# A change to a kernel

A Trainium2 kernel in raw Bass. Each change is traced through the code before it is run; then its result is given, and at the end why.

## The inputs

The reference program's inputs, by name, type and shape:

~~~text
x: float32 [32, 128, 128]
cond_256: float32 [32, 32]
cond_64: float32 [32, 64]
L0_cond_input_basis: float32 [32, 128]
L0_cond_mode_to_rank: float32 [32, 64]
L0_cond_output_basis: float32 [64, 128]
L0_attn_W_q: float32 [128, 128]
L0_attn_W_k: float32 [128, 128]
L0_attn_W_v: float32 [128, 128]
L0_attn_W_o: float32 [128, 128]
L0_attn_gn_weight: float32 [128]
L0_attn_gn_bias: float32 [128]
L0_cond2_rms_w: float32 [128]
L0_cond2_wg_W: float32 [128, 8]
L0_cond2_wg_b: float32 [8]
L0_cond2_gg_W: float32 [32, 8]
L0_cond2_gg_b: float32 [8]
L0_cond2_W1: float32 [8, 128, 256]
L0_cond2_b1: float32 [8, 256]
L0_cond2_W2: float32 [8, 256, 256]
L0_cond2_b2: float32 [8, 256]
L0_cond2_W3: float32 [8, 256, 128]
L0_cond2_b3: float32 [8, 128]
L0_ffn_w_gate: float32 [8, 128]
L0_ffn_W1: float32 [8, 128, 512]
L0_ffn_b1: float32 [8, 512]
L0_ffn_W2: float32 [8, 512, 128]
L0_ffn_b2: float32 [8, 128]
L1_cond_Wqkv: float32 [384, 128]
L1_cond_bqkv: float32 [384]
L1_cond_Wout: float32 [128, 128]
L1_cond_bout: float32 [128]
L1_cond_Wc1: float32 [128, 160]
L1_cond_bc1: float32 [128]
L1_cond_Wc2: float32 [16, 128]
L1_cond_bc2: float32 [16]
L1_cond_We1: float32 [128, 32]
L1_cond_be1: float32 [128]
L1_cond_We2: float32 [128, 128]
L1_cond_be2: float32 [128]
L1_cond_ln_g: float32 [128]
L1_cond_ln_b: float32 [128]
L1_attn_Wq: float32 [128, 1024]
L1_attn_Wk: float32 [128, 1024]
L1_attn_Wv: float32 [128, 1024]
L1_attn_Wb: float32 [128, 8]
L1_attn_Wa: float32 [128, 8]
L1_attn_A_log: float32 [8]
L1_attn_dt_bias: float32 [8]
L1_attn_Wg: float32 [128, 1024]
L1_attn_o_norm_w: float32 [128]
L1_attn_Wo: float32 [1024, 128]
L1_attn_W_fc: float32 [128, 512]
L1_attn_W_proj: float32 [512, 128]
L1_cond2_q_right: float32 [4, 32]
L1_cond2_spectral_gate: float32 [1, 1, 1, 32]
L1_ffn_W_in: float32 [128, 512]
L1_ffn_b_in: float32 [512]
L1_ffn_W_out: float32 [512, 128]
L1_ffn_b_out: float32 [128]
~~~

## The kernel

This version passes the check below. Parts that the changes do not touch are left out, as marked.

~~~python
from contextlib import ExitStack
import concourse.bass as bass
import numpy as np
from concourse import mybir
B = 32
T = 128
D = 128
GB = 4
GROUPS = B // GB
GT = GB * T
NE = 8
HALVES = 2
# ... lines 13 to 21 left out
class Chain:
    def __init__(self, eng, sem):
        self.eng, self.sem, self.base, self.n = eng, sem, 0, 0
    def turn(self, it, per_turn, before=0):
        self.base, self.n = it * per_turn + before, 0
# ... lines 27 to 37 left out
    def sb(self, name, shape, dt=F32):
        return self.ctx.enter_context(self.nc.sbuf_tensor(f"{self.stage}_{name}", shape, dt))
# ... lines 40 to 86 left out
        last = nc.vector.max(g["t8"][:, b, :], c["e"][:, n * GB + b, :])
# ... lines 88 to 91 left out
        last = nc.vector.match_replace(g["rest"][:, b, :], g["t8"][:, b, :], c["e"][:, n * GB + b, :], 2.0)
# ... lines 93 to 163 left out
def pair_weights(nc, ch, c, one, total):
# ... lines 165 to 167 left out
    ch.link(nc.vector.reciprocal(total[:], total[:]))
# ... lines 169 to 173 left out
def mixing_basis(nc, w, c, dram, start_loads):
    K, R = 32, 64
    with ExitStack() as ctx:
# ... lines 177 to 200 left out
        with nc.Block() as block:
# ... lines 202 to 211 left out
            def _(act):
# ... lines 213 to 216 left out
                nc.scalar.activation(qs[:], row_ps[:, 0, :], ACT.Sqrt).then_inc(roots, 1)
# ... lines 218 to 232 left out
            def _(dve):
# ... lines 234 to 247 left out
                before = ch.n
                def eliminate(turn):
# ... lines 250 to 254 left out
                    ch.link(nc.vector.reciprocal(rp[:], row_ps[:, 0, col[0]]))
# ... lines 256 to 261 left out
                    ch.link(nc.vector.reciprocal(rp[:], row1[:, col[1]]))
                    ch.link(nc.vector.scalar_tensor_tensor(fac[:], cols[:, col[1]], -1.0, rp[:], ALU.mult, ALU.mult))
                    ch.link(nc.vector.scalar_tensor_tensor(a[:], row1[:], fac[:], a[:], ALU.mult, ALU.add))
                with dve.Fori(0, R // 4) as pair:
                    ch.turn(pair, 2 * LINKS, before)
                    for k in range(2):
                        eliminate(pair * 2 + k)
                ch.turn(0, 0, before + R // 2 * LINKS)
                nc.vector.tensor_tensor(diag[:, 0, :], w["ident"][0:R, 0:R], cols[0:R, :], ALU.mult).then_inc(picked, 1)
                dve.wait_ge(roots, 1)
                ch.link(nc.vector.reciprocal(qs[:], qs[:]))
# ... lines 273 to 279 left out
def retention(nc, w, c, dram, landed):
# ... lines 281 to 283 left out
    with ExitStack() as ctx:
# ... lines 285 to 306 left out
        minus_half = m.sb("minus_half", [128, GB])
# ... lines 308 to 314 left out
        (primed, proj_made, proj_kept, hid_made, hid_kept, q_made, q_kept, k_made, k_kept, v_made, v_kept, qm_made,
         s_made, p_made, raw_kept, p3_made, y_made, means, mean_made, spreads, var_made, affine, yn_kept, o_made, x1_kept, sq_kept, turned,
         gn_var, gn_root, gate_seen, late_seen, rms_var, rms_root, chain, pool_chain) = (m.sem(s) for s in (
             "primed", "proj_made", "proj_kept", "hid_made", "hid_kept", "q_made", "q_kept", "k_made", "k_kept",
# ... lines 319 to 326 left out
        with nc.Block() as block:
# ... lines 328 to 333 left out
            def _(pool):
# ... lines 335 to 340 left out
                def norm_root(n):
                    pool.wait_ge(gn_var, n + 1)
                    nc.gpsimd.tensor_tensor(scale[:], scale[:], minus_half[:], ALU.pow).then_inc(gn_root, 1)
                def gate_root(n):
                    pool.wait_ge(rms_var, n + 1)
                    nc.gpsimd.tensor_tensor(rms[:], rms[:], minus_half[:], ALU.pow).then_inc(rms_root, 1)
                ch.link(nc.gpsimd.memset(minus_half[:], -0.5))
# ... lines 348 to 366 left out
            def _(pe):
# ... lines 368 to 377 left out
                def project_q(v):
                    pe.wait_ge(hid_kept, v + 1)
                    nc.tensor.matmul(xa[:], c["obw"][:, 0:D], hid[:], start=True, stop=True).then_inc(q_made, 1)
# ... lines 381 to 541 left out
            def _(dve):
# ... lines 543 to 553 left out
                def keep_q(v):
                    dve.wait_ge(q_made, v + 1)
# ... lines 556 to 679 left out
def tiles_first(nc, m, w, c, dram, E2, loaded_2):
# ... lines 681 to 698 left out
    turned, x_kept, staged, h1_made, h1_kept, h2_made, h2_kept, y_made, y_kept = (
        m.sem(s) for s in ("turned", "x_kept", "staged", "h1_made", "h1_kept", "h2_made", "h2_kept", "y_made", "y_kept"))
# ... lines 701 to 714 left out
    def tensor(pe):
        def turn(t):
            pe.wait_ge(gathered[t % XR], 16 * (t // XR + 1))
            if t >= 2:
                pe.wait_ge(x_kept, t - 1)
# ... lines 720 to 722 left out
        def first_layer(t):
            pe.wait_ge(x_kept, t + 1)
# ... lines 725 to 773 left out
    def vector(dve):
# ... lines 775 to 780 left out
        def keep_x(t):
# ... lines 782 to 784 left out
            nc.vector.tensor_copy(xT[:, t % 2, :], xT_ps[t % 2][:, 0:SLOTS]).then_inc(x_kept, 1)
# ... lines 786 to 811 left out
def field_basis(nc, m, w, c, dram, banks):
# ... lines 813 to 827 left out
    first, r_kept, fp_made, var, root, normed, turned, turn_kept, logits, peak, exps, fa, stored, chain = (
        m.sem("f_" + s) for s in ("first", "r_kept", "fp_made", "var", "root", "normed", "turned", "turn_kept",
# ... lines 830 to 844 left out
    def scalar(act):
        nc.scalar.activation(c["expA"][:], w["Alog"][:], ACT.Exp)
        act.wait_ge(var, 1)
        nc.scalar.activation(rstd[:], rstd[:], ACT.Sqrt).then_inc(root, 1)
        act.wait_ge(peak, 1)
        nc.scalar.activation(e[:], fa_ps[:], ACT.Exp, bias=mx[:], accum_out=z[:]).then_inc(exps, 1)
    def vector(dve):
# ... lines 852 to 862 left out
        dve.wait_ge(root, 1)
        ch.link(nc.vector.reciprocal(rstd[:], rstd[:]))
# ... lines 865 to 873 left out
        ch.link(nc.vector.reciprocal(z[:], z[:]))
# ... lines 875 to 1003 left out
def tiles_second(nc, m, w, c, dram):
# ... lines 1005 to 1020 left out
    turned, x_kept, staged, h_made, h_kept, y_made, y_kept = (
        m.sem(s) for s in ("turned", "x_kept", "staged", "h_made", "h_kept", "y_made", "y_kept"))
# ... lines 1023 to 1033 left out
    def tensor(pe):
        def turn(t):
            pe.wait_ge(gathered[t % XR], 16 * (t // XR + 1))
            if t >= 2:
                pe.wait_ge(x_kept, t - 1)
# ... lines 1039 to 1041 left out
        def first_layer(t):
            pe.wait_ge(x_kept, t + 1)
# ... lines 1044 to 1072 left out
    def vector(dve):
# ... lines 1074 to 1079 left out
        def keep_x(t):
# ... lines 1081 to 1083 left out
            nc.vector.tensor_copy(xT[:, t % 2, :], xT_ps[t % 2][:, 0:SLOTS]).then_inc(x_kept, 1)
# ... lines 1085 to 1107 left out
def combine_second(nc, m, w, c, dram, turn_ps, stored, YS):
# ... lines 1109 to 1115 left out
    weighed, mixed, turned, x_kept, padded, primed = (m.sem("mix_" + s) for s in ("weighed", "mixed", "turned", "x_kept", "padded", "primed"))
    def sync(sp):
# ... lines 1118 to 1123 left out
        for u in range(GROUPS):
            if u + YR < GROUPS:
                load_results(sp, u + YR, yt, YR, loaded, mixed, dram["y2"])
            sp.wait_ge(x_kept, u + 1)
# ... lines 1128 to 1131 left out
    def tensor(pe):
        for u in range(GROUPS):
            pe.wait_ge(mixed, u + 1)
            if u >= 2:
                pe.wait_ge(x_kept, u - 1)
# ... lines 1137 to 1139 left out
    def vector(dve):
# ... lines 1141 to 1144 left out
        def residual(u):
# ... lines 1146 to 1148 left out
            nc.vector.tensor_tensor(x2T[:, u % 2, :], turn_ps[u % 2], c["x1T"][:, u, :], ALU.add).then_inc(x_kept, 1)
# ... lines 1150 to 1181 left out
def field_attention(nc, w, c, dram):
# ... lines 1183 to 1185 left out
    with ExitStack() as ctx:
# ... lines 1187 to 1230 left out
        names = ("primed q_made q_kept k_made k_kept km_made v_made v_kept vm_made c1_kept t_made t_kept z_made z_kept z_exp coh_kept "
                 "s_made peak exps rz_made fe_made f_made f_kept turned pt_kept y_made y_kept o_made a_kept sq_kept ms_made "
                 "ba_kept r_made dg_made rt_made h_kept scaled z_sized ba_exp one_kept ln_kept g_kept al_exp al_turned al_out "
                 "fa_in vf_made yv_made xsum_kept a_stored h_stored be_stored al_stored chain rooting").split()
# ... lines 1235 to 1239 left out
        with nc.Block() as block:
# ... lines 1241 to 1275 left out
            def _(pool):
# ... lines 1277 to 1307 left out
                def root(u):
                    pool.wait_ge(s["ba_kept"], u + 1)
                    nc.gpsimd.tensor_tensor(r[:], ms[:], half_power[:], ALU.pow).then_inc(s["r_made"], 1)
                    pool.wait_ge(s["r_made"], u + 1)
                    nc.gpsimd.tensor_tensor(dg[:], w["ident"][:].unsqueeze(1).to_broadcast([128, GB, T]),
                                            r[:].unsqueeze(2).to_broadcast([128, GB, T]), ALU.mult).then_inc(s["dg_made"], 1)
# ... lines 1314 to 1320 left out
                with pool.Fori(0, TURNS) as it:
                    for half in range(2):
# ... lines 1323 to 1332 left out
                        root(u)
# ... lines 1334 to 1337 left out
                root(GROUPS)
            @block.tensor
            def _(pe):
                def project_q(vv, h, load, kept):
# ... lines 1342 to 1344 left out
                    nc.tensor.matmul(xa[:], w["WqT1"][:], xT[:, h, :], start=True, stop=True).then_inc(s["q_made"], 1)
# ... lines 1346 to 1477 left out
            def _(act):
                def keep_q(vv, h):
                    act.wait_ge(s["q_made"], vv + 1)
# ... lines 1481 to 1544 left out
            def _(dve):
# ... lines 1546 to 1561 left out
                def coherence(u, h):
# ... lines 1563 to 1565 left out
                    nc.vector.reciprocal(coh[:, h, :, :], coh[:, h, :, :]).then_inc(s["coh_kept"], 1)
# ... lines 1567 to 1569 left out
                def norm_before(n, slot):
                    dve.wait_ge(s["exps"], n * HQ + EXPS0)
                    dve.wait_ge(s["fe_made"], n - 1 + FE0)
                    nc.vector.reciprocal(rz[:, slot, :], zs[:, slot, :]).then_inc(s["rz_made"], 1)
# ... lines 1574 to 1600 left out
                def alpha_one():
# ... lines 1602 to 1604 left out
                    ch.link(nc.vector.reciprocal(beta[:, 0:GROUPS, :, :], beta[:, 0:GROUPS, :, :]))
# ... lines 1606 to 1628 left out
                before = ch.n
                LINKS = 2
                with dve.Fori(0, TURNS) as it:
                    ch.turn(it, 2 * LINKS, before)
# ... lines 1633 to 1663 left out
                ch.turn(0, 0, before + GROUPS * LINKS)
# ... lines 1665 to 1673 left out
def delta_rule(nc, w, dram, x3, late, start_late, late_in):
    H, HH = 8, 4
    BL, NB = 32, 4
    AHEAD = RING = 8
# ... lines 1678 to 1680 left out
    ROW_TURNS = B // RING
# ... lines 1682 to 1687 left out
    with ExitStack() as ctx:
# ... lines 1689 to 1694 left out
        ball = m.sb("ball", [128, GROUPS + 1, GB * H])
        bt = m.sb("bt", [128, H])
        kq = x3[:].rearrange("p g t -> p (g t)").rearrange("p (a h t) -> p a h t", a=2, h=H)
        sq = late[:, 0:2 * H * T].rearrange("p (h t) -> p h t", h=H)
        eye = m.sb("eye", [128, H, T])
        minus = m.sb("minus", [128, 1])
        nrow = m.sb("nrow", [128, 2 * T])
        arg = m.sb("arg", [128, 2 * H])
        rt = m.sb("rt", [128, 2 * H])
        qe = m.sb("qe", [128, RING, H])
        qn = m.sb("qn", [128, H])
        kn = m.sb("kn", [128, RING, H])
        ck = m.sb("ck", [128, H])
        dc = m.sb("dc", [128, 2, H, T])
        la = m.sb("la", [128, RING, H, 2 * T])
        ll = m.sb("ll", [128, BL, BL])
        dd = m.sb("dd", [128, BL, BL])
        prod = m.sb("prod", [128, BL * BL // 4])
        di = m.sb("di", [128, 2, GB * H, T])
        ct = m.sb("ct", [128, H, T])
        ad = m.sb("ad", [128, H, T])
        sv = m.sb("sv", [128, H, T])
        gw = m.sb("gw", [128, H, T])
# ... lines 1718 to 1723 stand in the diff
        qsq = m.sb("qsq", [128, B + 4])
        qn2 = m.sb("qn2", [128, 2])
        qc = m.sb("qc", [128, 2, 4])
        wsc = m.sb("wsc", [128, 2, HT])
        x_ps = [m.ps(f"xp{i}", [128, HH, 2 * T]) for i in range(2)]
        z_ps = [m.ps(f"zp{i}", [128, HH, T]) for i in range(2)]
        n_ps = m.ps("np", [128, GT])
        w_ps = m.ps("wp", [128, HH, T])
        k_rows, k_cols, q_cols = n_ps[:, 0:2 * T], n_ps[:, 256:256 + H], n_ps[:, 256 + H:256 + 2 * H]
        ring2 = lambda name: [m.sem(f"{name}{i}") for i in range(2)]
        hk_in, hv_in, at_in, al_in, x_stored, lanes_out, inv_in = (ring2(n) for n in (
            "hk_in", "hv_in", "at_in", "al_in", "x_stored", "lanes_out", "inv_in"))
        names = ("beta_in ll_in pre_made pre_kept pre_root inv_out primed folded kq_made kq_kept sq_kept n_made nrow_kept ncol_made ck_made kkq_made la_kept "
# ... lines 1737 to 1743 stand in the diff
                self.n, self.two, self.four = t * RING + k, t * (RING // 2) + k // 2, t * (RING // GB) + k // GB
                self.half, self.pair, self.b, self.slot = k % 2, k // GB % 2, k % GB, k % RING
                self.group = bass.ds(self.four + 1, 1)
                self.group_v = bass.ds((t + 1) * (RING // GB) + (k // GB - 1), 1)
        def turns(eng, step, begin=lambda t: None):
            with eng.Fori(0, ROW_TURNS - 1) as t:
                begin(t)
                for k in range(RING):
                    step(t, k)
            begin(ROW_TURNS - 1)
            for k in range(RING):
                step(ROW_TURNS - 1, k)
        def looped(t):
            return not isinstance(t, int)
        heads = [slice(i * HH, (i + 1) * HH) for i in range(2)]
        def group_of(t, k):
            return None if looped(t) or k == 0 else k - 1
# ... lines 1761 to 1766 stand in the diff
            def _(sp):
                def load_tokens(buf, src, r, sem):
                    sp.dma_start(buf[:, r.half, :], dram[src][r.group_v if buf is hv else r.group, :, r.b * T:(r.b + 1) * T].squeeze(0)).then_inc(sem[r.half], 16)
                def load_alpha(r):
                    sp.dma_start(al[:, r.half, :], dram["alpha"][r.group, r.b * H:(r.b + 1) * H, :].rearrange("u h t -> u (h t)")
                                 .to_broadcast([128, H * T])).then_inc(al_in[r.half], 16)
                def store_lanes(p):
                    sp.wait_ge(s["la_kept"], p.n * 2 + 2)
                    for g in range(NB):
                        sp.dma_start(dram["lanes"][p.pair, g, p.b * H:(p.b + 1) * H, :, :].rearrange("h j i -> j h i"),
                                     la[g * BL:(g + 1) * BL, p.slot, :, g * BL:(g + 1) * BL]).then_inc(lanes_out[p.half], 16)
                def load_lanes(p, before):
                    for half in range(2):
                        sp.wait_ge(lanes_out[half], p.four * 128 + 128)
                    if before:
                        sp.wait_ge(s["dd_made"], p.four)
                    sp.dma_start(ll[:].rearrange("p j i -> p (j i)"),
                                 dram["lanes"][p.pair, :, :, :, :].rearrange("g h j i -> (g h) (j i)")).then_inc(s["ll_in"], 16)
                def move_inverses(p):
                    sp.wait_ge(s["dd_made"], p.four + 1)
                    sp.dma_start(dram["inverses"][p.pair, :, :, :, :].rearrange("g h i j -> (g h) (i j)"),
                                 dd[:].rearrange("p i j -> p (i j)")).then_inc(s["inv_out"], 16)
                    sp.wait_ge(s["inv_out"], p.four * 16 + 16)
# ... lines 1790 to 1792 left out
                def store_x(r):
                    sp.wait_ge(s["x_kept"], r.n + 2)
# ... lines 1795 to 1801 left out
                def step(t, k):
                    r = Row(t, k)
                    load_tokens(aT, "aT", r, at_in)
                    if not looped(t) and k == 0:
# ... lines 1806 to 1809 left out
                    if looped(t):
                        sp.wait_ge(s["la_kept"], r.n * 2 + 2 * AHEAD)
                        load_alpha(Row(t, k + AHEAD + 1))
                    if k % GB == GB - 1 and (looped(t) or k + 1 < RING):
                        move_inverses(Row(t, k + 1))
                    if looped(t):
                        sp.wait_ge(s["n_made"], r.n + AHEAD + 1)
                        load_tokens(hk, "hT", Row(t, k + AHEAD + 2), hk_in)
                    store_x(Row(t, k - 1))
                    if looped(t) or k + 2 < RING:
                        sp.wait_ge(s["g_made"], r.n * 2 + 2)
                        load_tokens(hv, "hT", Row(t, k + 2), hv_in)
                    if looped(t):
                        p = Row(t, k + AHEAD)
# ... lines 1824 to 1827 left out
                for k in range(2):
                    load_tokens(hk, "hT", Row(0, k), hk_in)
                    load_alpha(Row(0, k))
                for k in range(2):
                    load_tokens(hv, "hT", Row(0, k), hv_in)
                load_tokens(aT, "aT", Row(0, -1), at_in)
# ... lines 1834 to 1836 left out
                for k in range(AHEAD):
                    sp.wait_ge(s["n_made"], k + 1)
                    load_tokens(hk, "hT", Row(0, k + 2), hk_in)
                    store_lanes(Row(0, k))
                    if k + 2 <= AHEAD:
                        load_alpha(Row(0, k + 2))
                    if k == GB - 1:
                        load_lanes(Row(0, k), False)
                move_inverses(Row(0, 0))
                load_lanes(Row(0, RING - 1), True)
                turns(sp, step)
                store_x(Row(ROW_TURNS - 1, RING - 1))
# ... lines 1849 to 1853 left out
            def _(pe):
# ... lines 1855 to 1877 left out
                def norms(p, before=True):
                    pe.wait_ge(s["sq_kept"], p.n + 1)
                    if before:
# ... lines 1881 to 1905 left out
                    pe.wait_ge(s["og_kept"], r.n * 2 + i + 1)
                    nc.tensor.matmul(z_ps[i][:].rearrange("p h t -> p (h t)"), hv[:, r.half, :], w["dWv"][:, i * GT:(i + 1) * GT],
                                     start=True, stop=True).then_inc(s["v_made"], 1)
                def solve(r, wave):
                    if wave == 0:
                        pe.wait_ge(s["c_kept"], r.n * 2 + 1)
                        pe.wait_ge(s["g_kept"], r.n * 2 + 1)
                        pe.wait_ge(s["low_made"], r.n + 1)
                    else:
                        pe.wait_ge(s["z_kept"], r.n * SOLVED[-1] + SOLVED[wave])
                    if wave == PAIRS // 2:
                        pe.wait_ge(s["c_kept"], r.n * 2 + 2)
                        pe.wait_ge(s["g_kept"], r.n * 2 + 2)
                        pe.wait_ge(s["high_made"], r.n + 1)
                    for j in range(2):
                        for pair, g in pieces(wave):
                            h = 2 * pair + j
                            last = nc.tensor.matmul(z_ps[h // HH][g * BL:(g + 1) * BL, h % HH, :], ct[:, h, g * BL:(g + 1) * BL], sv[:, h, :],
                                                    start=True, stop=True)
                    last.then_inc(s["z_made"], 1)
                def attend(r, i):
                    pe.wait_ge(s["z_kept"], r.n * SOLVED[-1] + (SOLVED[-1] if i else SOLVED[WAVES - PAIRS // 2 - 1] + 1))
                    pe.wait_ge(s["ad_kept"], r.n * 2 + i + 1)
                    for j, h in enumerate(range(i * HH, (i + 1) * HH)):
                        last = nc.tensor.matmul(z_ps[i][:, j, :], ad[:, h, :], sv[:, h, :], start=True, stop=True)
                    last.then_inc(s["o_made"], 1)
                def turn_output(r, i):
                    pe.wait_ge(s["o_done"], r.n * 2 + i + 3)
                    if i == 1:
                        pe.wait_ge(s["ot_kept"], r.n * 2 + 3)
                    for j, h in enumerate(range(i * HH, (i + 1) * HH)):
                        last = nc.tensor.transpose(w_ps[:, j, :], og[:, h, :], w["ident"][:])
                    last.then_inc(s["ot_made"], 1)
                def output(r, some):
                    if some.start == 0:
                        pe.wait_ge(s["ot_kept"], r.n * 2 + 4)
                    for h in some:
                        last = nc.tensor.matmul(w_ps[:, 0, :], w["dWo"][:, h, :], oT[:, h, :], start=(h == 0), stop=(h == H - 1))
                    if some.stop == H:
                        last.then_inc(s["wo_made"], 1)
                def feed(r, g, j):
                    if j == 0:
                        pe.wait_ge(late_in, LATE)
                        pe.wait_ge(s["mlp_in"], g * 32 + 32)
                    if j % 2 == 0:
                        pe.wait_ge(s["ad_kept"], r.n * 2 + j // 2 + 1)
                    nc.tensor.matmul(fc_ps[j], w["Wfc"][:, j * D:(j + 1) * D], slot(g)[0], start=True, stop=True).then_inc(s["fc_made"], 1)
                def mean_square(g):
                    pe.wait_ge(s["msq_kept"], g + 1)
                    nc.tensor.matmul(n_ps[:], w["mean"][:], slot(g)[2], start=True, stop=True).then_inc(s["mm_made"], 1)
                def project_back(g):
                    pe.wait_ge(s["rl_kept"], g * HT + HT)
                    if g == 0:
# ... lines 1959 to 1964 left out
                def turn_quaternions():
                    pe.wait_ge(s["sides_made"], 1)
                    pe.wait_ge(s["mm_read"], 3)
                    nc.tensor.matmul(n_ps[:, 0:D], side[:, 0, :], side[:, 1, :], start=True, stop=True).then_inc(s["rot_made"], 1)
                def turn_weights():
                    pe.wait_ge(s["win_made"], 1)
# ... lines 1971 to 1973 left out
                    last.then_inc(s["win_turned"], 1)
                def step(t, k):
                    r, q, p, before, g = Row(t, k), Row(t, k + AHEAD), Row(t, k + AHEAD + 1), Row(t, k - 1), group_of(t, k)
                    if r.b == 0:
                        pe.wait_ge(inv_in[r.pair], (t + 1) * 16 * NB)
                    for i in range(2):
                        if looped(t) or k == 0:
                            pe.wait_ge(s["sq_kept"], r.n + AHEAD + 1)
                        else:
                            pe.wait_ge(s["ad_kept"], (r.n - 1) * 2 + i + 1)
                            if g is not None and g > 0:
                                pe.wait_ge(s["y_kept" if i else "rl_kept"], g if i else g * HT)
                        invert(r, i)
                    if looped(t):
                        norm_columns(q)
                    for i in range(2):
                        project_v(r, i)
                    if looped(t):
                        for i in range(2):
                            pe.wait_ge(s["ad_kept"], r.n * 2 + i + 1)
                            key_products(q, i)
                    for i in range(2):
                        project_gate(r, i)
                    for wave in range(WAVES):
                        solve(r, wave)
                        if looped(t) and wave < len(FILL) - 1:
                            project_kq(p, range(FILL[wave], FILL[wave + 1]))
                        if g is not None and wave in FED:
                            feed(r, g, FED.index(wave))
                        if wave == 1:
                            turn_output(before, 0)
                        if wave == 3:
                            turn_output(before, 1)
                        if wave == 4:
                            output(before, range(0, 2))
                    if g is not None:
                        if g == 3:
                            pe.wait_ge(s["rot_kept"], 1)
                        if g == 5:
                            pe.wait_ge(s["win_kept"], 1)
                        if g > 0:
                            pe.wait_ge(s["mm_read"], g)
                        mean_square(g)
                    for i in range(2):
                        attend(r, i)
                    output(before, range(2, H))
                    if g is not None:
                        project_back(g)
                    if g == 2:
                        turn_quaternions()
                    if g == 4:
                        turn_weights()
                    if looped(t):
                        norms(p)
                project_ahead(Row(0, 0))
                for k in range(AHEAD + 1):
                    p = Row(0, k)
                    norms(p, k > 0)
                    if k < AHEAD:
                        project_ahead(Row(0, k + 1))
                        norm_columns(p)
                        for i in range(2):
                            if k:
                                pe.wait_ge(s["la_kept"], 2 * k + i - 1)
                            key_products(p, i)
                pe.wait_ge(s["la_kept"], 2 * AHEAD)
                pe.wait_ge(s["pre_kept"], 4 * AHEAD + 4)
                pe.wait_ge(s["primed"], 1)
                pe.wait_ge(s["folded"], 1)
                turns(pe, step)
                last = Row(ROW_TURNS - 1, RING - 1)
                for i in range(2):
                    turn_output(last, i)
                output(last, range(H))
            @block.scalar
            def _(act):
                def square(p):
                    nc.scalar.activation(sq[:], kq[:, p.half, :, :], ACT.Square).then_inc(s["sq_kept"], 1)
                def keep_ahead(p):
                    for i in range(4):
                        act.wait_ge(s["pre_made"], p.n * 4 + i + 1)
                        nc.scalar.activation(kq[:, p.half, 2 * i:2 * i + 2, :].rearrange("p h t -> p (h t)"),
                                             z_ps[i % 2][:].rearrange("p h t -> p (h t)"), ACT.Silu).then_inc(s["pre_kept"], 1)
                    act.wait_ge(s["pre_kept"], p.n * 4 + 4)
                    square(p)
                def keep_kq(p, i):
                    act.wait_ge(s["kq_made"], (p.n - AHEAD - 1) * 2 + i + 1)
                    nc.scalar.activation(kq[:, p.half, heads[i], :], x_ps[i][:], ACT.Silu).then_inc(s["kq_kept"], 1)
                def keep_v(r):
                    for i in range(2):
                        act.wait_ge(s["v_made"], r.n * 2 + i + 1)
                        nc.scalar.activation(sv[:, heads[i], :], z_ps[i][:], ACT.Silu).then_inc(s["v_kept"], 1)
# ... lines 2066 to 2073 stand in the diff
                            last = nc.scalar.activation(og[:, h, :], og[:, h, :], ACT.Identity, scale=rt[:, H + h:H + h + 1])
                        last.then_inc(s["o_done"], 1)
                def scale_v(r):
                    act.wait_ge(s["v_kept"], r.n * 2 + 2)
                    for h in range(HH, H):
                        last = nc.scalar.activation(sv[:, h, :], sv[:, h, :], ACT.Identity, scale=kn[:, r.slot, h:h + 1])
                    last.then_inc(s["high_made"], 1)
                def square_group(g):
                    act.wait_ge(s["mlp_in"], g * 32 + 32)
                    nc.scalar.activation(slot(g)[2], slot(g)[0], ACT.Square).then_inc(s["msq_kept"], 1)
                def keep_fed(g, j):
                    if g == 0 and j == 0:
                        act.wait_ge(s["la_kept"], 2 * B)
                        act.wait_ge(al_in[0], 16 * (B // 2 + 1))
                    elif g > 1 and j == 0:
                        act.wait_ge(s["f2_made"], (g - 1) * HT)
                    act.wait_ge(s["fc_made"], g * HT + j + 1)
                    if g == 1:
                        act.wait_ge(s["f2_first"], j + 1)
                    nc.scalar.activation(rl[:, j, :], fc_ps[j], ACT.Relu).then_inc(s["rl_kept"], 1)
                    if g == 0:
                        act.wait_ge(s["rl_kept"], j + 1)
                        nc.scalar.activation(f2[:, j, :], rl[:, j, :], ACT.Square).then_inc(s["f2_first"], 1)
                def square_output(r, i):
                    act.wait_ge(s["o_made"], r.n * 2 + i + 1)
                    for j in range(HH):
                        last = nc.scalar.activation(ad[:, i * HH + j, :], z_ps[i][:, j, :], ACT.Square, scale=T ** -0.5,
                                                    accum_out=ms[:, i * HH + j:i * HH + j + 1])
# ... lines 2102 to 2108 stand in the diff
                    keep_v(r)
                    for i in range(2):
                        act.wait_ge(s["g_made"], r.n * 2 + i + 1)
                        nc.scalar.activation(gw[:, heads[i], :], z_ps[i][:], ACT.Silu).then_inc(s["g_kept"], 1)
                    scale_v(r)
                    if g is not None:
                        square_group(g)
                        keep_fed(g, 0)
                    turn_kept(before, 0)
                    if looped(t):
                        keep_kq(p, 0)
                    if g is not None:
                        keep_fed(g, 1)
                        keep_fed(g, 2)
                    turn_kept(before, 1)
                    if g is not None:
                        keep_fed(g, 3)
                    if looped(t):
                        keep_kq(p, 1)
                        act.wait_ge(s["kq_kept"], (p.n - AHEAD - 1) * 2 + 2)
# ... lines 2129 to 2136 stand in the diff
                for k in range(AHEAD + 1):
                    keep_ahead(Row(0, k))
                act.wait_ge(s["ck_made"], AHEAD)
# ... lines 2140 to 2146 stand in the diff
            def _(pool):
                ch = Chain(pool, s["inverting"])
                def inverses(p, before):
                    if before:
                        pool.wait_ge(s["inv_out"], p.four * 16)
                    pool.wait_ge(s["ll_in"], p.four * 16 + 16)
                    ch.link(nc.gpsimd.tensor_tensor(dd[:], ll[:].rearrange("p j i -> p i j"), minus[:].unsqueeze(2).to_broadcast([128, BL, BL]), ALU.mult))
                    ch.link(nc.gpsimd.tensor_tensor(dd[:].rearrange("p i j -> p (i j)")[:, 0:BL * BL:BL + 1], w["ones"][:, 0:BL], w["ones"][:, 0:BL], ALU.mult))
                    for a in range(1, BL - 1):
                        below = BL - 1 - a
                        pr = prod[:, 0:below * a].rearrange("p (i j) -> p i j", j=a)
                        ch.link(nc.gpsimd.tensor_tensor(pr, ll[:, a, a + 1:].unsqueeze(2).to_broadcast([128, below, a]),
                                                        dd[:, a, 0:a].unsqueeze(1).to_broadcast([128, below, a]), ALU.mult))
                        last = nc.gpsimd.tensor_tensor(dd[:, a + 1:, 0:a], dd[:, a + 1:, 0:a], pr, ALU.subtract)
                        if a < BL - 2:
                            ch.link(last)
                        else:
                            last.then_inc(s["dd_made"], 1)
                def add_group(g):
                    pool.wait_ge(s["mlp_in"], g * 32 + 32)
                    nc.gpsimd.tensor_tensor(slot(g)[1], slot(g)[1], slot(g)[0], ALU.add).then_inc(s["xs_made"], 1)
                def square_hidden(g):
                    pool.wait_ge(s["y_made"], g)
# ... lines 2170 to 2175 stand in the diff
                nc.gpsimd.memset(og[:], 0.0).then_inc(s["primed"], 1)
                start = ch.n
                inverses(Row(0, 0), False)
                before = ch.n
                each = before - start
                with pool.Fori(0, ROW_TURNS - 1) as t:
                    ch.turn(t, 2 * each, before)
                    for k in (GB, 2 * GB):
                        inverses(Row(t, k), True)
                ch.turn(0, 0, before + each * 2 * (ROW_TURNS - 1))
                inverses(Row(ROW_TURNS - 1, GB), True)
                add_group(0)
# ... lines 2188 to 2193 stand in the diff
                def keep_rows(p):
                    ch.link(nc.vector.tensor_scalar(bt[:], ball[:].rearrange("p g h -> p (g h)")[:, bass.ds(p.n * H, H)], 0.0, None, ALU.add))
                    dve.wait_ge(s["n_made"], p.n + 1)
                    nc.vector.tensor_copy(nrow[:], k_rows).then_inc(s["nrow_kept"], 1)
                def keep_columns(p, squares, eps_q):
                    dve.wait_ge(s["ncol_made"], p.n + 1)
                    ch.link(nc.vector.tensor_scalar(squares, k_cols, EPS, None, ALU.add))
                    nc.vector.tensor_scalar(eps_q, q_cols, EPS, EPS * T, ALU.add, ALU.mult)
                    ch.link(nc.vector.reciprocal(ck[:], squares))
                    nc.vector.tensor_tensor(ck[:], ck[:], bt[:], ALU.mult).then_inc(s["ck_made"], 1)
                def decays(p):
                    dve.wait_ge(al_in[p.half], p.two * 16 + 16)
                    dcf = dc[:, p.half, :, :].rearrange("p h t -> p (h t)")
                    ch.link(nc.vector.tensor_tensor_scan(dcf, al[:, p.half, :], eye[:].rearrange("p h t -> p (h t)"), 0.0, ALU.mult, ALU.add))
                def keep_la(p, i):
                    dve.wait_ge(s["ck_made"], p.n + 1)
                    dve.wait_ge(s["kkq_made"], p.n * 2 + i + 1)
                    by_kind = lambda ap: ap.rearrange("p (a t) -> p a t", t=T)
                    for j, h in enumerate(range(i * HH, (i + 1) * HH)):
                        last = nc.vector.scalar_tensor_tensor(by_kind(la[:, p.slot, h, :]), by_kind(x_ps[i][:, j, :]), ck[:, h:h + 1],
                                                              dc[:, p.half, h, :].unsqueeze(1).to_broadcast([128, 2, T]), ALU.mult, ALU.mult)
                    last.then_inc(s["la_kept"], 1)
                def scale_v(r):
                    dve.wait_ge(s["v_kept"], r.n * 2 + 1)
                    nc.vector.tensor_tensor(sv[:, heads[0], :], sv[:, heads[0], :], kn[:, r.slot, heads[0]].unsqueeze(2).to_broadcast([128, HH, T]),
# ... lines 2219 to 2226 left out
                def residual(r):
# ... lines 2228 to 2230 left out
                    nc.vector.tensor_tensor(xo[:, r.half, :], aT[:, r.half, :], w_ps[:, 0, :], ALU.add).then_inc(s["x_kept"], 1)
                def inverse_mean_square(g):
# ... lines 2233 to 2235 left out
                    nc.vector.reciprocal(slot(g)[3], slot(g)[3]).then_inc(s["r2_made"], 1)
# ... lines 2237 to 2243 left out
                def quaternions():
# ... lines 2245 to 2249 left out
                    nc.vector.tensor_scalar(qn2[:], qn2[:], TINY, None, ALU.add).then_inc(s["q_made"], 1)
# ... lines 2251 to 2253 left out
                def sides():
                    dve.wait_ge(s["q_root"], 1)
                    ch.link(nc.vector.reciprocal(qn2[:], qn2[:]))
# ... lines 2257 to 2260 left out
                    last.then_inc(s["sides_made"], 1)
                def keep_rotation():
                    dve.wait_ge(s["rot_made"], 1)
                    nc.vector.tensor_copy(w["rotT"][:], n_ps[:, 0:D]).then_inc(s["rot_kept"], 1)
                def scales(i, name):
                    ch.link(nc.vector.tensor_reduce(wsc[:, i, :], w[name], AX.X, ALU.max, apply_absolute_value=True))
                    ch.link(nc.vector.tensor_scalar(wsc[:, i, :], wsc[:, i, :], TINY, None, ALU.max))
                    ch.link(nc.vector.reciprocal(wsc[:, i, :], wsc[:, i, :]))
# ... lines 2269 to 2274 left out
                def input_weights():
                    nc.vector.tensor_copy(w["in_scale"][:], wsc[:, 0, :])
                    integers(0, "WinT").then_inc(s["win_made"], 1)
                def keep_input_weights():
                    dve.wait_ge(s["win_turned"], 1)
                    nc.vector.tensor_copy(w["win"][:].rearrange("p j h -> p (j h)"), n_ps[:]).then_inc(s["win_kept"], 1)
                def output_weights():
                    ch.link(integers(1, "Wout2"))
                    ch.link(nc.vector.reciprocal(wsc[:, 1, :], wsc[:, 1, :]))
# ... lines 2284 to 2297 left out
                        keep_input_weights()
                    if g == 6:
                        output_weights()
                def step(t, k):
                    r, q, before, g = Row(t, k), Row(t, k + AHEAD), Row(t, k - 1), group_of(t, k)
                    if looped(t):
                        keep_rows(q)
                    for i in range(2):
                        dve.wait_ge(s["ca_made"], r.n * 2 + i + 1)
                        nc.vector.tensor_tensor(ct[:, heads[i], :], x_ps[i][:, :, 0:T],
                                                w["offblock"][:].unsqueeze(1).to_broadcast([128, HH, T]), ALU.mult).then_inc(s["c_kept"], 1)
                    if looped(t):
                        keep_columns(q, arg[:, 0:H], qn[:])
                        decays(q)
                        keep_la(q, 0)
                    if g is not None:
                        prepare(g)
                    scale_v(r)
                    if looped(t):
                        keep_la(q, 1)
                    for wave in range(WAVES):
                        solve(r, wave)
                    if g is not None:
                        inverse_mean_square(g)
# ... lines 2322 to 2336 stand in the diff
                nc.vector.memset(rt[:], 1.0).then_inc(s["rs_made"], 1)
                ch.link(nc.vector.tensor_copy(eye[:], w["ident"][:].unsqueeze(1).to_broadcast([128, H, T])))
                nc.vector.tensor_scalar(w["dWo"][:], w["dWo"][:], w["onw"][:], None, ALU.mult).then_inc(s["folded"], 1)
                dve.sem_inc(s["og_kept"], 2)
                dve.wait_ge(s["beta_in"], 16)
                for k in range(AHEAD):
                    p = Row(0, k)
                    decays(p)
                    keep_rows(p)
                    keep_columns(p, kn[:, p.slot, :], qe[:, p.slot, :])
                    for i in range(2):
                        keep_la(p, i)
                dve.wait_ge(s["pre_root"], 1)
                before = ch.n
                links = RING * 4
                turns(dve, step, lambda t: ch.turn(t, links, before))
                residual(Row(ROW_TURNS - 1, RING - 1))
def last_layer(nc, w, dram, x3):
    HT = 4
    A16 = 32767.0
    TINY = 1e-8
    LAST_ONE = GROUPS - 1
    with ExitStack() as ctx:
# ... lines 2360 to 2382 left out
        names = ("x_in sq_kept fc_made rl_kept f2_low f2_high ms_made r2_read r2_made xs_made y_made y_scaled x3_made xr_made xr_kept am_made "
                 "peak_made peak_turned one_made one_spread shifted scaled h_scaled xi_rounded xi_made x3b_made h_made h_kept t_low_made t_high_made "
                 "t_low t_high o_made o_kept chain").split()
        s = {n: m.sem(n) for n in names}
        pieces = lambda g: 2 if g == 0 else 1
        before = lambda g: sum(pieces(i) for i in range(g))
        def parts(g, first):
            return [slice(first + i * 2 // pieces(g), first + (i + 1) * 2 // pieces(g)) for i in range(pieces(g))]
        with nc.Block() as block:
# ... lines 2392 to 2401 left out
            def _(pe):
# ... lines 2403 to 2420 left out
                def output(g):
                    if g > 1:
                        pe.wait_ge(s["o_kept"], g - 1)
                    for i in range(pieces(g)):
                        for high in range(2):
                            pe.wait_ge(s["t_high" if high else "t_low"], before(g) + i + 1)
# ... lines 2427 to 2453 left out
            def _(act):
# ... lines 2455 to 2462 left out
                def round_low(g):
                    for i, part in enumerate(parts(g, 0)):
                        act.wait_ge(s["t_low_made"], before(g) + i + 1)
# ... lines 2466 to 2485 left out
            def _(pool):
                def round_high(g):
                    for i, part in enumerate(parts(g, 2)):
                        pool.wait_ge(s["t_high_made"], before(g) + i + 1)
# ... lines 2490 to 2505 left out
            def _(dve):
# ... lines 2507 to 2510 left out
                def scale(k):
# ... lines 2512 to 2517 left out
                    ch.link(nc.vector.reciprocal(sc[:, k:k + 1], s_ps[:, 128:129]))
# ... lines 2519 to 2544 left out
                nc.vector.reciprocal(r2[:], r2[:]).then_inc(s["r2_made"], 1)
# ... lines 2546 to 2557 left out
                nc.vector.reciprocal(gsc[:], gsc[:]).then_inc(s["scaled"], 1)
# ... lines 2559 to 2563 left out
                ch.link(nc.vector.reciprocal(isc[:], sc[:, 1:2]))
# ... lines 2565 to 2739 left out
    I = {k: nc.dram_tensor(f"in_{k}_dram", shape, F32, kind="ExternalInput").ap() for k, shape in INPUTS.items()}
# ... lines 2741 to 2744 left out
~~~

## The check

Each version is built for the chip and then run in the instruction-level simulator with its race detector on. The run must end, and the outputs must be finite and agree with the reference within bounds. A version can fail by a data race, a semaphore race, a deadlock, NaN or inf, wrong values, a read of memory that it has not written, or a refusal by the build. The simulator fills memory that was never written with NaN and refuses most reads of bytes that still belong to an earlier tile.

## Change 1, to the kernel above

~~~diff
--- before.py
+++ after.py
@@ -1718,6 +1718,7 @@
         og = m.sb("og", [128, H, T])
         oT = m.sb("oT", [128, H, T])
         ms = m.sb("ms", [128, H])
+        minus_half = m.sb("minus_half", [128, H])
         rl = al[:].rearrange("p a t -> p (a t)").rearrange("p (j t) -> p j t", j=HT)
         f2 = dc[:].rearrange("p a h t -> p (a h t)").rearrange("p (j t) -> p j t", j=HT)
         side = eye[:].rearrange("p h t -> p (h t)").rearrange("p (i z t) -> p i z t", i=2, z=4)[:, :, 0, :]
@@ -1737,7 +1738,7 @@
                  "ca_made c_kept ad_kept g_made g_kept v_made v_kept low_made high_made z_made z_kept o_made osq_kept og_kept "
                  "arg_made root_made rs_made o_done ot_made ot_kept wo_made x_kept dd_made chain inverting "
                  "mlp_in msq_kept fc_made rl_kept f2_first f2_made mm_made mm_read r2_made y_made y_scaled y_kept xs_made "
-                 "q_made q_root sides_made rot_made rot_kept win_made win_turned win_kept").split()
+                 "turn_root q_made q_root sides_made rot_made rot_kept win_made win_turned win_kept").split()
         s = {n: m.sem(n) for n in names}
         class Row:
             def __init__(self, t, k):
@@ -1761,6 +1762,8 @@
         def slot(g):
             whole = la[:, g + 1, :, :].rearrange("p h t -> p (h t)")
             return [whole[:, i * GT:(i + 1) * GT] for i in range(4)]
+        def by_power(t, k):
+            return not looped(t) and k >= 2
         fc_ps = [x_ps[j // 2][:].rearrange("p h t -> p (h t)")[:, j % 2 * GT:(j % 2 + 1) * GT] for j in range(HT)]
         with nc.Block() as block:
             @block.sync
@@ -2066,8 +2069,12 @@
                 def turn_kept(r, i):
                     act.wait_ge(s["ot_made"], r.n * 2 + i + 3)
                     nc.scalar.copy(oT[:, heads[i], :], w_ps[:]).then_inc(s["ot_kept"], 1)
-                def scale_output(r):
-                    act.wait_ge(s["rs_made"], r.n + 2)
+                def scale_output(t, k):
+                    r = Row(t, k)
+                    if by_power(t, k):
+                        act.wait_ge(s["turn_root"], k - 1)
+                    else:
+                        act.wait_ge(s["rs_made"], r.n + 2)
                     for i in range(2):
                         act.wait_ge(s["og_kept"], r.n * 2 + i + 3)
                         for h in range(i * HH, (i + 1) * HH):
@@ -2102,7 +2109,7 @@
                     last.then_inc(s["osq_kept"], 1)
                 def step(t, k):
                     r, p, before, g = Row(t, k), Row(t, k + AHEAD + 1), Row(t, k - 1), group_of(t, k)
-                    scale_output(before)
+                    scale_output(t, k - 1)
                     for i in range(2):
                         act.wait_ge(s["c_kept"], r.n * 2 + i + 1)
                         nc.scalar.copy(ad[:, heads[i], :], x_ps[i][:, :, T:]).then_inc(s["ad_kept"], 1)
@@ -2129,8 +2136,9 @@
                         square(p)
                     for i in range(2):
                         square_output(r, i)
-                    act.wait_ge(s["arg_made"], r.n + 1)
-                    nc.scalar.activation(rt[:], arg[:], ACT.Sqrt).then_inc(s["root_made"], 1)
+                    if not by_power(t, k):
+                        act.wait_ge(s["arg_made"], r.n + 1)
+                        nc.scalar.activation(rt[:], arg[:], ACT.Sqrt).then_inc(s["root_made"], 1)
                     if g == 0:
                         act.wait_ge(s["q_made"], 1)
                         nc.scalar.activation(qn2[:], qn2[:], ACT.Sqrt).then_inc(s["q_root"], 1)
@@ -2140,7 +2148,7 @@
                 nc.scalar.activation(kn[:], kn[:], ACT.Sqrt).then_inc(s["pre_root"], 1)
                 turns(act, step)
                 last = Row(ROW_TURNS - 1, RING - 1)
-                scale_output(last)
+                scale_output(ROW_TURNS - 1, RING - 1)
                 for i in range(2):
                     turn_kept(last, i)
             @block.gpsimd
@@ -2170,6 +2178,12 @@
                     for j in range(HT):
                         pool.wait_ge(s["rl_kept"], g * HT + j + 1)
                         nc.gpsimd.tensor_tensor(f2[:, j, :], rl[:, j, :], rl[:, j, :], ALU.mult).then_inc(s["f2_made"], 1)
+                def root(k):
+                    r = Row(ROW_TURNS - 1, k)
+                    pool.wait_ge(s["arg_made"], r.n + 1)
+                    pool.wait_ge(s["o_done"], r.n * 2 + 2)
+                    nc.gpsimd.tensor_tensor(rt[:, H:], arg[:, H:], minus_half[:], ALU.pow).then_inc(s["turn_root"], 1)
+                nc.gpsimd.memset(minus_half[:], -0.5)
                 ch.link(nc.gpsimd.memset(minus[:], -1.0))
                 nc.gpsimd.memset(di[:], 0.0)
                 nc.gpsimd.memset(xo[:], 0.0)
@@ -2188,6 +2202,7 @@
                 for g in range(1, RING - 1):
                     add_group(g)
                     square_hidden(g)
+                    root(g + 1)
             @block.vector
             def _(dve):
                 ch = Chain(dve, s["chain"])
@@ -2322,15 +2337,18 @@
                     for i in range(2):
                         dve.wait_ge(s["osq_kept"], r.n * 2 + i + 1)
                         nc.vector.tensor_tensor(og[:, heads[i], :], z_ps[i][:], gw[:, heads[i], :], ALU.mult).then_inc(s["og_kept"], 1)
+                    if by_power(t, k - 1):
+                        dve.wait_ge(s["turn_root"], k - 2)
                     nc.vector.tensor_tensor(arg[:, H:], ms[:], qe[:, r.slot, :], ALU.add).then_inc(s["arg_made"], 1)
                     residual(before)
                     if looped(t):
                         dve.wait_ge(s["arg_made"], r.n + 1)
                         nc.vector.tensor_copy(qe[:, r.slot, :], qn[:])
-                    dve.wait_ge(s["root_made"], r.n + 1)
-                    if looped(t):
-                        nc.vector.tensor_copy(kn[:, r.slot, :], rt[:, 0:H])
-                    nc.vector.reciprocal(rt[:, H:], rt[:, H:]).then_inc(s["rs_made"], 1)
+                    if not by_power(t, k):
+                        dve.wait_ge(s["root_made"], r.n + 1)
+                        if looped(t):
+                            nc.vector.tensor_copy(kn[:, r.slot, :], rt[:, 0:H])
+                        nc.vector.reciprocal(rt[:, H:], rt[:, H:]).then_inc(s["rs_made"], 1)
                     if g is not None:
                         keep_group(g)
                 nc.vector.memset(arg[:], 1.0)
~~~

### Trace

1. Hunks in order.
   - New SBUF tile `minus_half` [128, 8] fp32, 32 bytes per partition.
   - New semaphore `turn_root`.
   - `by_power(t, k)`: true only in the static last turn (t = 3) for k >= 2.
   - ScalarE `scale_output(t, k)` waits on `turn_root` or `rs_made`.
   - ScalarE `step` and the tail call pass (t, k).
   - The ScalarE `Sqrt` into `rt`, with its `arg_made` wait, is skipped for k = 2..7 of the last turn.
   - GpSimd gains `root(k)` and an unlinked memset, then calls `root(g + 1)` for g = 1..6.
   - VectorE waits on `turn_root` before writing `arg[:, H:]`, and skips the `root_made` wait and the reciprocal on those rows.

2. Counts of `turn_root`. With B = 32 and RING = 8, ROW_TURNS = 4. The last turn is rows 24..31, and the new path covers rows 26..31. `root(2)` raises it to 1, `root(4)` to 3, `root(7)` to 6. `scale_output(3, 2)` waits for 2 - 1 = 1, (3, 4) for 3, and the tail (3, 7) for 6. Each wait names exactly its own row. GpSimd is the sole incrementer and nothing in the block clears the semaphore.

3. Counts of `rs_made`. The memset of `rt` gives 1, and row n then gives n + 2. `scale_output(0, -1)` has n = -1 and waits for 1. A middle trip, t = 1, k = 3, scales row 10 and waits for 12. The last user is (3, 1), row 25, waiting for 27; VectorE still produces it, since `by_power(3, 1)` is false. `root_made` likewise ends at 26 on both sides.

4. Does `root(k)` read the right `arg`? VectorE increments `arg_made` once per row, so row 26 makes 27 and `pool.wait_ge(s["arg_made"], r.n + 1)` asks for 27. Could row 27 overwrite `arg` first? At k = 3 VectorE waits for `turn_root` >= 1, meaning `root(2)` has finished. At k = 7 it waits for 5, which is `root(6)`. At k = 2 there is no new wait, but the previous reader was row 25's Sqrt, and VectorE waited for `root_made` 26 in row 25.

5. Does `root(k)` overwrite `rt[:, H:]` while ScalarE still uses it as scale? `o_done` rises by 2 per `scale_output`, starting with row -1, so after row m it is 2(m + 2). `root(2)` waits for 26*2 + 2 = 54 = 2(25 + 2): row 25's scaling is over. `root(7)` waits for 64 = 2(30 + 2). Row 25's Sqrt and reciprocal writes are behind the same chain: the reciprocal raises `rs_made` to 27, ScalarE waits for it, then `o_done` rises. The write is ordered.

6. What did ScalarE lose with the `arg_made` wait? It protected `ms`, which `square_output` of the next row rewrites through `accum_out`, against VectorE's read of `ms[:]`. In step k + 1 ScalarE begins with `scale_output(t, k - 1)` for the step's own k. For row 26 it waits for `turn_root` 1, which follows `arg_made` 27, the completion of that very read. Row 27's `square_output` comes later on ScalarE. The same holds through row 31. The protection remains by way of GpSimd.

7. What did VectorE lose with the `root_made` wait? Besides `rt`, it implied that ScalarE had finished its work up to Sqrt. VectorE already waits in the same row for `dve.wait_ge(s["osq_kept"], r.n * 2 + i + 1)` with i = 1, signalled by the second `square_output`; only Sqrt stood between the two, and it is gone in these rows. The `g == 0` Sqrt of `qn2` is at k = 1, on the old path. Nothing for `keep_group` or the next row's `ct`, `sv` or `og` is weakened. `kn` copies happen only in looped turns.

8. Who writes `minus_half` before the first read? `nc.gpsimd.memset(minus_half[:], -0.5)` has no increment. Program order alone on GpSimd is not a barrier between cores, as the Trainium skill's GPSIMD Engine Reference says. The next instruction is `ch.link(nc.gpsimd.memset(minus[:], -1.0))`, whose completion needs all eight cores, each having first done its share of the earlier memset. The body of `link` is left out, but `inverses` depends on it for every dependent step. Each core also reads only its own partitions here. `primed` after the unlinked `di` memset uses the same in-order completion. `ch.n` is unchanged by the unlinked memset, so Chain bases hold.

9. Legality: `tensor_tensor` with `ALU.pow` on GpSimd appears elsewhere with fp32 SBUF operands. Here the three operands are `rt[:, 8:16]`, `arg[:, 8:16]` and `minus_half`, all [128, 8] in SBUF; none is PSUM. `arg` is mean square plus a positive epsilon term, so x^-0.5 is finite and equals the former reciprocal of sqrt. Columns 0:H of `rt` are not needed after the loops.

10. Deadlock: GpSimd order is `inverses(Row(3, 4))`, `add_group(0)`, then per g `add_group(g)`, `square_hidden(g)`, `root(g + 1)`. Take k = 2, g = 1. `inverses` needs `ll_in` 128 and `inv_out` 112, both supplied from SP's looped turns. `add_group(1)` needs `mlp_in` 64, which TensorE's `feed` needs in step 2 as well. `square_hidden(1)` needs `y_made` >= 1 (`project_back(0)`, step 1) and `rl_kept` 5..8, produced by `keep_fed` before ScalarE's `square_output` in step 2. So every predecessor is available no later than `arg_made` 27.

11. Does blocking in `root` starve others? After `root(2)` come `add_group(2)` and `f2_made` for group 2, used in steps from k = 3: `keep_fed(3, 0)` at k = 4 waits for `f2_made` 8, made by `square_hidden(2)` before `root(3)`. `project_back(g)` needs group g's squares, which precede `root(g + 1)`. For `arg_made` of step k, TensorE must reach `attend`, which stands before `project_back(g)`. At k = 7, `square_hidden(6)` precedes `root(7)`, and the tail scaling waits for 6. No cycle shows. The waiters on `xs_made` are left out; the printed group schedule uses group g in step g + 1.

12. Space grows by 32 bytes and semaphores by one; the totals cannot be formed from the printed lines.

13. Weighing: the riskiest new access is GpSimd's write of `rt[:, H:]` beside ScalarE's scale reads, closed by `pool.wait_ge(s["o_done"], r.n * 2 + 2)`. The second is the `ms` reuse, closed by the `turn_root` wait at the head of the next step. Remaining doubt lies in the unseen `xs_made` users and the space total. The forecast is a pass.

Verdict before the run: it passes the check (chance of passing: 90 in 100).

### Result

The version failed with a data race.

~~~text
PsumBankConflict: PSUM bank conflict (core 0): PE WRITE(delta_wp) and the earlier DVE READ(delta_wp) both use PSUM bank 7, partitions 0-31, and nothing orders them: the earlier instruction is DVE instruction #3270 and engine PE is only synchronized with DVE instructions through #3269.
Prior Instruction I-19306 : DVE TensorTensor wait:S[delta_x_stored0]>=256 out=[dt.float32@delta_xo_set:[[256, 128], [1, 128]]] in=[dt.float32@delta_aT_set:[[256, 128], [1, 128]], dt.float32@delta_wp_set:[[512, 128], [1, 128]]] op=AluOpType.add  update:S[delta_x_kept]++1
Current Instruction I-15839 :  PE Matmult wait:S[delta_o_done]>=65 out=[dt.float32@delta_wp_set:[[512, 128], [1, 128]]] in=[dt.float32@w_ident_set:[[128, 128], [1, 128]], dt.float32@delta_og_set:[[1024, 128], [1, 128]]] start_tensor_calc=True stop_tensor_calc=True is_transpose=True tile_size=(128, 128) tile_position=(0, 0) 
~~~

## Trying a fix

The message sets TensorE's write of `w_ps`, behind `o_done` >= 65, against VectorE's earlier read of `aT` and `w_ps`, which raises `x_kept`. As 65 = 31*2 + 0 + 3, the writer is the tail's `turn_output(last, 0)`; the reader is `residual(before)` for row 30, in step k = 7. Formerly the row's reciprocal came after that residual and raised `rs_made`, so `o_done` implied the read. The new `turn_root` wait in `scale_output` follows only `arg_made`, issued just before the residual: hence #3269 against #3270. For rows 26 to 30, `c_kept` of the next step, awaited before `turn_output`, still orders the read; the tail has no next step. TensorE must wait there for row 30's residual: row n makes `x_kept` n + 2, hence 32. A wait at the tail leaves the new root path untouched.

~~~diff
--- before.py
+++ after.py
@@ -2046,4 +2046,5 @@
                 turns(pe, step)
                 last = Row(ROW_TURNS - 1, RING - 1)
+                pe.wait_ge(s["x_kept"], last.n + 1)
                 for i in range(2):
                     turn_output(last, i)
~~~

`last.n + 1` is 32, the count that row 30's residual makes, so the tail transposes follow its read of `w_ps`. That residual needs row 30's `output`, which TensorE issued before the tail, so no cycle arises. The increment to 33 needs `wo_made` of row 31 and comes after the wait. No space or semaphore is added. A hidden second fault could remain after the tail, but little code follows, so a pass is likely. Chance of passing: 92 in 100.

The patched version passed the check.

The run confirms that the wait for 32 ends the bank conflict and neither deadlocks nor uncovers another failure; the patched version was not run on a chip. It cures the fault. The same wait before ScalarE's tail `scale_output` would also serve. "follows only `arg_made`" is false: `root` also has `pool.wait_ge(s["o_done"], r.n * 2 + 2)`, for the row before; that count adds no order after row 30's residual. That `residual` waits for `wo_made` was guessed from left-out lines.

## Why change 1 failed

Two engines that touch one PSUM bank and quadrant need an order that a semaphore carries. The Trainium skill's PSUM page says that a TensorE write meeting a VectorE read there raises `PSUM_COLLISION` and corrupts the read. A chip is exposed whenever the residual is late; that timing was not run.

The trace in hindsight. Step 7 was too narrow. It asked "What did VectorE lose with the `root_made` wait?" and never asked what the removed `rs_made` increment had told ScalarE and, through `o_done`, TensorE. `w_ps` was never examined.

Steps 2 and 5 checked the counts of `turn_root` and `o_done` correctly, but no step asked whether the new wait carries every ordering that `rs_made` carried. Following the tail call `turn_output(last, i)`, and setting the printed `residual` beside it, would have shown the gap. Step 13 consequently ranked `rt` and `ms` as the risks and missed this bank, so its sentence on the remaining doubt and its forecast were false. The patched version adds the order at that call and leaves the counts of those two steps as they were.

To carry over. When a signal is replaced by one that rests on an earlier instruction of the same producer, list every instruction of that producer between the two increments and find a remaining wait that covers its buffers for each consumer down the chain that touches the same buffers or PSUM banks. Check the tail after the loop separately, since it lacks the waits that the next iteration supplies.
